# A change to a kernel

A Trainium2 kernel in raw Bass. Each change is traced through the code before it is run; then its result is given, and at the end why.

## The inputs

From the reference program:

~~~python
kernel_name = 'mk_decoder_preln_d4_seqx_r8_5f64c3'
~~~

The reference program's inputs, by name, type and shape:

~~~text
x: float32 [4, 512, 128]
ctx_1024: float32 [4, 77, 128]
mask_BxS2_bk1: bool [4, 77]
L0_attn_W_qkv: float32 [128, 2048]
L0_attn_W_z: float32 [128, 1024]
L0_attn_W_b: float32 [128, 16]
L0_attn_W_a: float32 [128, 16]
L0_attn_dt_bias: float32 [16]
L0_attn_A_log: float32 [16]
L0_attn_conv_w: float32 [2048, 4]
L0_attn_norm_w: float32 [64]
L0_attn_W_out: float32 [1024, 128]
L0_xattn_Wq: float32 [128, 128]
L0_xattn_bq: float32 [128]
L0_xattn_Wk: float32 [128, 128]
L0_xattn_bk: float32 [128]
L0_xattn_Wv: float32 [128, 128]
L0_xattn_bv: float32 [128]
L0_xattn_Wo: float32 [128, 128]
L0_xattn_bo: float32 [128]
L0_ffn_gate_w: float32 [16, 128]
L0_ffn_gate_bias: float32 [16]
L0_ffn_w1: float32 [16, 64, 128]
L0_ffn_w2: float32 [16, 128, 64]
L0_ffn_w3: float32 [16, 64, 128]
L0_ffn_ws1: float32 [64, 128]
L0_ffn_ws2: float32 [128, 64]
L0_ffn_ws3: float32 [64, 128]
L1_attn_c_attn_w: float32 [384, 128]
L1_attn_c_attn_b: float32 [384]
L1_attn_q2l_w: float32 [32, 8]
L1_attn_q2l_b: float32 [32]
L1_attn_kv2l_w: float32 [32, 8]
L1_attn_kv2l_b: float32 [32]
L1_attn_l2o_w: float32 [8, 32]
L1_attn_l2o_b: float32 [8]
L1_attn_wqk_w: float32 [32, 32]
L1_attn_wqk_b: float32 [32]
L1_attn_cproj_w: float32 [128, 128]
L1_attn_cproj_b: float32 [128]
L1_xattn_Wq: float32 [128, 128]
L1_xattn_bq: float32 [128]
L1_xattn_Wk: float32 [128, 128]
L1_xattn_bk: float32 [128]
L1_xattn_Wv: float32 [128, 128]
L1_xattn_bv: float32 [128]
L1_xattn_Wo: float32 [128, 128]
L1_xattn_bo: float32 [128]
L1_ffn_router_DE: float32 [128, 8]
L1_ffn_w1_eDF: float32 [8, 128, 352]
L1_ffn_w3_eDF: float32 [8, 128, 352]
L1_ffn_w2_eFD: float32 [8, 352, 128]
L1_ffn_ws1_DF: float32 [128, 352]
L1_ffn_ws3_DF: float32 [128, 352]
L1_ffn_ws2_FD: float32 [352, 128]
L2_attn_Wk: float32 [128, 128]
L2_attn_Wq: float32 [128, 128]
L2_attn_Wv: float32 [128, 128]
L2_attn_Wo: float32 [128, 128]
L2_attn_bo: float32 [128]
L2_attn_kln_g: float32 [8]
L2_attn_kln_b: float32 [8]
L2_attn_qln_g: float32 [8]
L2_attn_qln_b: float32 [8]
L2_xattn_Wq: float32 [128, 1024]
L2_xattn_Wkv: float32 [128, 2048]
L2_xattn_Wo: float32 [1024, 128]
L2_xattn_bo: float32 [128]
L2_ffn_Wq: float32 [128, 512]
L2_ffn_Wk: float32 [128, 512]
L2_ffn_Wv: float32 [128, 512]
L2_ffn_Wqa: float32 [128, 64]
L2_ffn_Wqb: float32 [64, 512]
L2_ffn_Wka: float32 [128, 64]
L2_ffn_Wkb: float32 [64, 512]
L2_ffn_Wg1a: float32 [128, 16]
L2_ffn_Wg1b: float32 [16, 512]
L2_ffn_bg1: float32 [512]
L2_ffn_Wg2a: float32 [128, 16]
L2_ffn_Wg2b: float32 [16, 512]
L2_ffn_bg2: float32 [512]
L2_ffn_We: float32 [128, 4]
L2_ffn_Wga: float32 [128, 64]
L2_ffn_Wgb: float32 [64, 512]
L2_ffn_norm_w: float32 [64]
L2_ffn_Wo: float32 [512, 128]
L3_attn_W_in: float32 [512, 128]
L3_attn_conv_w: float32 [256, 1, 4]
L3_attn_conv_b: float32 [256]
L3_attn_W_ssm: float32 [258, 256]
L3_attn_A_log: float32 [2]
L3_attn_D_skip: float32 [2]
L3_attn_dt_bias: float32 [2]
L3_attn_W_out: float32 [128, 256]
L3_xattn_weight: float32 [128, 128]
L3_xattn_kp_w: float32 [128, 128]
L3_xattn_kp_b: float32 [128]
L3_ffn_ln_w: float32 [128]
L3_ffn_ln_b: float32 [128]
L3_ffn_router_w: float32 [128, 8]
L3_ffn_gate_w: float32 [8, 128, 256]
L3_ffn_up_w: float32 [8, 128, 256]
L3_ffn_down_w: float32 [8, 256, 128]
L3_ffn_sh_gate: float32 [128, 256]
L3_ffn_sh_up: float32 [128, 256]
L3_ffn_sh_down: float32 [256, 128]
~~~

## The kernel

This version passes the check below. Parts that the changes do not touch are left out, as marked.

~~~python
from contextlib import ExitStack
import numpy as np
import concourse.bass as bass
from concourse import mybir
F32 = mybir.dt.float32
I32 = mybir.dt.int32
BF16 = mybir.dt.bfloat16
U8 = mybir.dt.uint8
ALU = mybir.AluOpType
ACT = mybir.ActivationFunctionType
AX = mybir.AxisListType.X
P = 128
B, T, D = 4, 512, 128
NT = T // P
S2 = 77
OUT = 7
STAGES = list(range(12))
class Core:
# ... lines 19 to 21 left out
        self.half = ctx.enter_context(ExitStack())
# ... lines 23 to 32 left out
        self.psum = ctx.enter_context(nc.psum_tensor("psum", [P, 8, 512], F32))
    def sb(self, name, shape, dt=F32):
        return self.ctx.enter_context(self.nc.sbuf_tensor(name, shape, dt))
# ... lines 36 to 39 left out
    def sem(self, name):
        s = self.half.enter_context(self.nc.semaphore(name))
        self.half_sems.append(s.num)
        return s
# ... lines 44 to 54 left out
    def bank(self, n):
        return self.psum[:, n, :]
    def warm(self, pe, count, bank=OUT):
        for _ in range(count):
            pe.matmul(self.bank(bank), self.ident_bf[:, :], self.ident_bf[:, :].unsqueeze(1).to_broadcast([P, NT, P]),
                      start=True, stop=True)
# ... lines 61 to 65 left out
class Chain:
    def __init__(self, engine, sem, count=0):
        self.engine, self.sem, self.count = engine, sem, count
    def link(self, ins):
        self.count += 1
        ins.then_inc(self.sem, 1)
        self.engine.wait_ge(self.sem, self.count)
def newton_rsqrt(dve, chain, v, y, t):
    chain.link(dve.tensor_scalar(y.bitcast(I32), v.bitcast(I32), 1, None, ALU.arith_shift_right))
    chain.link(dve.tensor_scalar(y.bitcast(I32), y.bitcast(I32), -1, 0x5F3759DF, ALU.mult, ALU.add))
    for last in (False, False, True):
        chain.link(dve.scalar_tensor_tensor(out=t, in0=y, scalar=-0.5, in1=y, op0=ALU.mult, op1=ALU.mult))
        chain.link(dve.tensor_tensor(t, t, v, ALU.mult))
        chain.link(dve.scalar_tensor_tensor(out=t if last else y, in0=t, scalar=0.5 if last else 1.5, in1=y,
                                            op0=ALU.add, op1=ALU.mult))
    chain.link(dve.tensor_tensor(y, y, t, ALU.add))
class Norm:
# ... lines 83 to 87 left out
        self.var = m.sb("norm_var", [P, NT])
        self.rstd = m.sb("norm_rstd", [P, NT])
        self.tmp = m.sb("norm_tmp", [P, NT])
        sem = m.pass_sem
        self.chain = sem("norm_chain")
# ... lines 93 to 106 left out
    def block(self, add, bias=None, keep=False, norm=True, turn=True, scale=None, shift=None, src=None, eps=1e-5):
        m, nc, u, h, k = self.m, self.m.nc, self.uses, self.turns, self.keeps
        src = m.x if src is None else src
        with nc.Block(no_gpsimd_drain=True) as block:
            @block.scalar
            def _(act):
                for half in range(2 if turn else 0):
                    act.wait_ge(self.xn_turned, 2 * h + half + 1)
                    act.activation(m.xnT[:, half * 2 * P:(half + 1) * 2 * P], m.psum[:, half, 0:2 * P], ACT.Identity,
                                   scale=1.0 if scale is None else scale,
                                   bias=0.0 if shift is None else shift)
# ... lines 118 to 166 left out
def experts_stage(m, name, w, E, inter, route, weigh_output):
# ... lines 168 to 179 left out
    with ExitStack() as ctx:
        sb = lambda n, shape, dt=F32: ctx.enter_context(nc.sbuf_tensor(f"{name}_{n}", shape, dt))
        sem = lambda n: m.sem(f"{name}_{n}")
# ... lines 183 to 185 left out
        gated = sb("gated_x", [P, 2, T])
        gate = sb("gate", [P, NT, E])
# ... lines 188 to 190 left out
        chain_sem = sem("chain")
        logits_ready = sem("logits")
        sig_ready = sem("sig")
        gate_ready = sem("gate")
        gate_turned = sem("gate_turned")
        gateT_ready = sem("gateT")
        spread_ready = sem("spread")
        gated_ready = sem("gated")
# ... lines 199 to 202 left out
        with nc.Block(no_gpsimd_drain=True) as block:
            @block.tensor
            def _(pe):
# ... lines 206 to 209 left out
                def spread(g):
# ... lines 211 to 302 left out
def route_grouped(m, lower16, lower4, bias):
    E, G = 16, 4
# ... lines 305 to 322 left out
def route_top1(m, lower):
    E = 8
# ... lines 325 to 331 left out
H = 16
HD = D // H
def cross_attention_stage(m, name, w):
    nc = m.nc
    G, R, W = 4, 4, 32
    quad = lambda r: slice(W * r, W * r + W)
    with ExitStack() as ctx:
        sb = lambda n, shape, dt=F32: ctx.enter_context(nc.sbuf_tensor(f"{name}_{n}", shape, dt))
        sem = lambda n: m.sem(f"{name}_{n}")
# ... lines 341 to 356 left out
        v_ready = sem("v")
# ... lines 358 to 369 left out
        HALF = T // 2
        with nc.Block(no_gpsimd_drain=True) as block:
# ... lines 372 to 445 left out
            def _(dve):
# ... lines 447 to 473 left out
                for half in range(2):
                    cols = slice(HALF * half, HALF * half + HALF)
# ... lines 476 to 483 left out
def causal_attention(m, name, q_of, k_of, head_of, v, ones_of, shared, mixed):
    nc = m.nc
    G, R, W, SLOTS = 4, 4, 32, 3
# ... lines 487 to 497 left out
        sb = lambda n, shape, dt=F32: ctx.enter_context(nc.sbuf_tensor(f"{name}_{n}", shape, dt))
        sem = lambda n: m.sem(f"{name}_{n}")
# ... lines 500 to 646 left out
def stage_l1_attn(m):
    nc, w = m.nc, m.weights("l1_attn")
    G, name = 4, "l1_attn"
    with ExitStack() as ctx:
        sb = lambda n, shape, dt=F32: ctx.enter_context(nc.sbuf_tensor(f"{name}_{n}", shape, dt))
        sem = lambda n: m.sem(f"{name}_{n}")
# ... lines 653 to 657 left out
        psb = lambda n, shape, dt=F32: pre.enter_context(nc.sbuf_tensor(f"{name}_{n}", shape, dt))
# ... lines 659 to 672 left out
        with nc.Block(no_gpsimd_drain=True) as block:
# ... lines 674 to 705 left out
            def _(act):
                for n in range(3):
                    act.wait_ge(qkv_psum, n + 1)
                    act.activation(qkv[:, n, :], m.bank(n), ACT.Identity,
                                   bias=w["qkv_b"][:, n:n + 1]).then_inc(qkv_ready, 1)
                for n in range(2 * G):
# ... lines 712 to 714 left out
                    act.activation(latent[:, n % 2, :], m.bank(3 + n % 2), ACT.Identity,
                                   bias=w["q2l_b" if n < G else "kv2l_b"]).then_inc(lat_ready, 1)
            @block.vector
            def _(dve):
                chain = Chain(dve, chain_sem)
                for n in range(2 * G + 1):
                    if n < 2 * G:
# ... lines 722 to 727 left out
                        if n >= G:
                            tmp = mixed[:, n - G, :]
                        else:
                            tmp = q[:, n, :]
# ... lines 732 to 747 left out
        y_ready = sem("y_ready")
# ... lines 749 to 760 left out
def stage_l2_attn(m):
    nc, w, name = m.nc, m.weights("l2_attn"), "l2_attn"
    with ExitStack() as ctx:
        sb = lambda n, shape, dt=F32: ctx.enter_context(nc.sbuf_tensor(f"{name}_{n}", shape, dt))
        sem = lambda n: m.sem(f"{name}_{n}")
# ... lines 766 to 770 left out
        psb = lambda n, shape, dt=F32: pre.enter_context(nc.sbuf_tensor(f"{name}_{n}", shape, dt))
        c = psb("centred", [P, 2, NT, D])
        sq = psb("square", [P, 2, NT, D])
        mean = psb("mean", [P, 2, NT * H])
        var = psb("var", [P, 2, NT * H])
        std = psb("std", [P, 2, NT * H])
        tmp = psb("tmp", [P, 2, NT * H])
# ... lines 778 to 783 left out
        with nc.Block(no_gpsimd_drain=True) as block:
# ... lines 785 to 802 left out
            def _(act):
# ... lines 804 to 806 left out
                for g in range(4):
                    act.activation(k[:, g, :], m.bank(4), ACT.Identity, scale=gain[:, 0, g:g + 1],
                                   bias=gain[:, 1, g:g + 1])
            @block.vector
            def _(dve):
                chain = Chain(dve, chain_sem)
# ... lines 813 to 818 left out
                spread = lambda a: a.unsqueeze(2).to_broadcast([P, NT * H, HD])
# ... lines 820 to 848 left out
def stage_l2_xattn(m):
    nc, w, name = m.nc, m.weights("l2_xattn"), "l2_xattn"
    W, J = 64, 8
    limit = 5.0 * W ** 0.5
    with ExitStack() as ctx:
        sb = lambda n, shape, dt=F32: ctx.enter_context(nc.sbuf_tensor(f"{name}_{n}", shape, dt))
        sem = lambda n: m.sem(f"{name}_{n}")
# ... lines 856 to 862 left out
        kv_psum = sem("kv_psum")
# ... lines 864 to 872 left out
        chain_sem = sem("chain")
        with nc.Block(no_gpsimd_drain=True) as block:
            @block.tensor
            def _(pe):
# ... lines 877 to 882 left out
                ins.then_inc(kv_psum, 1)
# ... lines 884 to 902 left out
                def project(j):
                    pe.wait_ge(mixed_ready, j + 1)
                    m.project(pe, mixed[:, j % 2, :], w["wo"][:, j, :], j == 0, j == J - 1).then_inc(out_done, 1)
# ... lines 906 to 917 left out
            def _(act):
                def query(j):
# ... lines 920 to 922 left out
                    act.activation(q[:, j % 2, :], m.bank(4), ACT.Copy).then_inc(q_ready, 1)
                query(0)
                for h in range(H):
# ... lines 926 to 930 left out
                    act.activation(prob[:, h % 3, :], clipped[:, h % 2, :], ACT.Exp,
                                   scale=W ** -0.5).then_inc(prob_ready, 1)
            @block.vector
            def _(dve):
                chain = Chain(dve, chain_sem)
# ... lines 936 to 944 left out
                dve.wait_ge(kv_psum, 1)
# ... lines 946 to 968 left out
        chain.link(dve.scalar_tensor_tensor(out=out, in0=src[:, i:i + T], scalar=taps[:, i:i + 1], in1=out,
                                            op0=ALU.mult, op1=ALU.add))
# ... lines 971 to 974 left out
    chain.link(act.activation(out, out, ACT.Exp, scale=-1.0))
    return act.activation(out, out, ACT.Ln, bias=1.0)
def stage_l3_attn(m):
    nc, w, name = m.nc, m.weights("l3_attn"), "l3_attn"
    NH, NS = 2, 64
    with ExitStack() as ctx:
        sb = lambda n, shape, dt=F32: ctx.enter_context(nc.sbuf_tensor(f"{name}_{n}", shape, dt))
        sem = lambda n: m.sem(f"{name}_{n}")
# ... lines 983 to 1014 left out
        y_ready = sem("y")
        chain_sem, act_chain = sem("chain"), sem("act_chain")
        last = lambda i: T - i * P
        with nc.Block(no_gpsimd_drain=True) as block:
            @block.tensor
            def _(pe):
# ... lines 1021 to 1061 left out
                for h in range(NH):
                    pe.wait_ge(y_ready, h + 1)
                    m.project(pe, y[:, h, :], w["w_out"][:, h, :], h == 0, h == NH - 1)
            @block.scalar
            def _(act):
                chain = Chain(act, act_chain)
                for c in range(NH):
                    act.wait_ge(in_psum, c + 1)
                    act.activation(xpad[:, c, 3:3 + T], m.bank(c), ACT.Copy).then_inc(x_ready, 1)
# ... lines 1071 to 1073 left out
                for c in range(NH):
                    act.wait_ge(conv_ready, c + 1)
                    act.activation(xs[:, c, :], conv[:, c, :], ACT.Silu,
                                   bias=w["conv_b"][:, c:c + 1]).then_inc(xs_ready, 1)
                act.wait_ge(ssm_psum, 1)
                act.activation(bT[:, :], m.bank(4), ACT.Copy)
                act.activation(cT[:, :], m.bank(5), ACT.Copy).then_inc(bc_ready, 1)
# ... lines 1081 to 1083 left out
                for n in range(2 * NT):
# ... lines 1085 to 1087 left out
                    act.activation(decay[:, n % 2, 0:last(n % NT)], m.psum[:, 2 * (n % 2), 0:last(n % NT)],
                                   ACT.Exp).then_inc(decay_ready, 1)
            @block.vector
            def _(dve):
                chain = Chain(dve, chain_sem)
# ... lines 1093 to 1097 left out
                dve.tensor_tensor(dt_raw[:, :, :], m.psum[:, 6, 0:NT * NH].rearrange("p (t h) -> p t h", h=NH),
                                  w["dt_bias"].unsqueeze(1).to_broadcast([P, NT, NH]), ALU.add).then_inc(dt_added, 1)
# ... lines 1100 to 1115 left out
                def output(h):
# ... lines 1117 to 1121 left out
                    dve.tensor_tensor(y[:, h, :], y[:, h, :], zs[:, h, :], ALU.mult).then_inc(y_ready, 1)
# ... lines 1123 to 1136 left out
def stage_l3_xattn(m):
    nc, w, name = m.nc, m.weights("l3_xattn"), "l3_xattn"
    with ExitStack() as ctx:
        sb = lambda n, shape, dt=F32: ctx.enter_context(nc.sbuf_tensor(f"{name}_{n}", shape, dt))
        sem = lambda n: m.sem(f"{name}_{n}")
        kernel_f = sb("kernel_f", [P, 3, 2, D])
        prod = sb("prod", [P, 2, 2, D])
        tmp = sb("tmp", [P, 2, 2, D])
# ... lines 1145 to 1149 left out
        chain_sem = sem("chain")
        with nc.Block(no_gpsimd_drain=True) as block:
# ... lines 1152 to 1169 left out
            def _(act):
# ... lines 1171 to 1173 left out
                act.activation(kernel_f[:, 2, :, :],
                               m.psum[:, 1, 0:2 * D].rearrange("p (f d) -> p f d", d=D),
                               ACT.Copy).then_inc(kernel_ready, 1)
            @block.vector
            def _(dve):
                chain = Chain(dve, chain_sem)
# ... lines 1180 to 1185 left out
                dve.tensor_tensor(tmp[:, 0, :, :], x[:, 1], kernel_f[:, 2, :, :], ALU.mult)
                chain.link(dve.tensor_tensor(tmp[:, 1, :, :], x[:, 0], kernel_f[:, 2, :, :], ALU.mult))
                dve.tensor_tensor(prod[:, 0, :, :], prod[:, 0, :, :], tmp[:, 0, :, :], ALU.subtract)
                dve.tensor_tensor(prod[:, 1, :, :], prod[:, 1, :, :], tmp[:, 1, :, :],
                                  ALU.add).then_inc(prod_ready, 1)
def stage_l2_ffn(m):
    nc, w, name = m.nc, m.weights("l2_ffn"), "l2_ffn"
    E, F, W, KD, NV = 4, 4, 64, 512, 5
    HH = 2 * F
    with ExitStack() as ctx:
        sb = lambda n, shape, dt=F32: ctx.enter_context(nc.sbuf_tensor(f"{name}_{n}", shape, dt))
        sem = lambda n: m.sem(f"{name}_{n}")
# ... lines 1198 to 1203 stand in the diff
        cmp = msb("cmp", [P, 2, NT, E, E])
        top = msb("top", [P, NT])
# ... lines 1206 to 1213 stand in the diff
        masks = msb("masks", [P, NT, 2, P])
        half_e = msb("half_e", [P, NT, E, 2])
        gk = msb("gk", [P, 2, 2, KD])
        gk_log = msb("gk_log", [P, 2, KD])
        k1 = msb("k1", [P, KD])
        k2 = msb("k2", [P, KD])
# ... lines 1220 to 1226 stand in the diff
        small = msb("small", [P, NT * F, 2 * NV])
# ... lines 1228 to 1233 stand in the diff
        low_psum = sem("low_psum")
        low_ready = sem("low")
        shifted = sem("shifted")
        logit_exp = sem("logit_exp")
        shares_ready = sem("shares")
        rows_psum = sem("rows_psum")
        rows_ready = sem("rows")
# ... lines 1241 to 1243 left out
        share_copied = sem("share_copied")
        masks_ready = sem("masks")
        chain_sem = sem("chain")
# ... lines 1247 to 1254 left out
        k_out_ready = sem("k_out")
        v_ready = sem("v_e")
# ... lines 1257 to 1261 left out
        q_e_ready = sem("q_e")
        mid_ready = sem("mid")
        att_psum = sem("att_psum")
        att_ready = sem("att")
        o_psum = sem("o_psum")
        o_read = sem("o_read")
        kv_psum = sem("kv_psum")
        scaled = sem("scaled")
        state_ready = sem("state")
        UNITS = ["k1", "v", "g1", "g2", "q1T", "k1T", "q2T", "k2", "rest0", "rest1", "k2T"]
        NU = len(UNITS)
        DVE_READS = ["g1", "g2", "k2"]
        ACT_READS = [u for u in UNITS if u not in DVE_READS]
        def read(n):
            t, name_ = n // NU, UNITS[n % NU]
            reads, s = (DVE_READS, by_dve) if name_ in DVE_READS else (ACT_READS, by_act)
            return s, t * len(reads) + reads.index(name_) + 1
        def number(t, name_):
            return NU * t + UNITS.index(name_)
        def bank(t, name_):
            return m.bank(number(t, name_) % 3)
        half_rows = lambda h: slice(W * h, W * h + W)
        tok = lambda t: slice(t * P, (t + 1) * P)
        LAST = NT - 1
        with nc.Block(no_gpsimd_drain=True) as block:
            @block.tensor
            def _(pe):
                def unit(t, name_, lhsT=None, rhs=None):
                    n = number(t, name_)
                    if n >= 3:
                        pe.wait_ge(*read(n - 3))
                    out = m.bank(n % 3)
                    x = m.xnT[:, tok(t)]
# ... lines 1295 to 1306 left out
                    else:
# ... lines 1308 to 1313 left out
                        if name_ == "rest0":
                            pe.wait_ge(*read(number(t, "g2")))
# ... lines 1316 to 1319 left out
                def sums(t, f):
                    u = F * t + f
                    if f == 0:
                        pe.wait_ge(*read(number(t, "g2")))
# ... lines 1324 to 1334 left out
                def scores(t, f):
# ... lines 1336 to 1340 left out
                    else:
                        pe.wait_ge(share_copied, 2)
# ... lines 1343 to 1348 left out
                def output(t, f):
                    u = F * t + f
                    if u >= 1:
                        pe.wait_ge(o_read, u)
                    else:
                        pe.wait_ge(share_copied, 3)
                    if t > 0:
                        pe.wait_ge(mid_ready, u - F + 1)
                        pe.wait_ge(q_e_ready, u - F + 1)
                        for n in range(NV):
                            for half in range(2):
                                rows = half_rows(half)
                                rhs = qg[rows, f % 2, 0, :] if n == 0 else q_e[rows, f % 2, n - 1, :]
                                pe.matmul(m.psum[rows, 6, 0:P], state_mid[rows, f % 2, n, :], rhs, start=n == 0,
                                          stop=n == NV - 1, skip_group_check=True)
                    pe.wait_ge(att_ready, u + 1)
                    for n in range(2):
                        for half in range(2):
                            h = 2 * f + half
                            ins = pe.matmul(m.psum[half_rows(half), 6, 0:P], v[:, t % 2, W * h:W * h + W],
                                            att[:, f % 2, half, n, :], start=t == 0 and n == 0, stop=True,
                                            skip_group_check=True)
                    ins.then_inc(o_psum, 1)
                def kv(t, f):
                    u = F * t + f
                    if t == LAST:
# ... lines 1375 to 1381 stand in the diff
                        pe.wait_ge(share_copied, 4)
                    for half in range(2):
                        h = 2 * f + half
                        cols = slice(W * h, W * h + W)
                        pe.matmul(m.psum[half_rows(half), 7, 0:W], k_out[:, t % 2, 0, cols], v[:, t % 2, cols],
                                  start=True, stop=True)
# ... lines 1388 to 1395 stand in the diff
                for t in range(NT):
                    ins = pe.matmul(m.psum[:, 5, t * E:(t + 1) * E], m.xnT[:, tok(t)], w["router"],
                                    start=True, stop=True)
                ins.then_inc(low_psum, 1)
# ... lines 1400 to 1405 left out
                m.warm(pe, 12, 6)
                pe.wait_ge(shares_ready, 2)
                for n, part in enumerate((own, share)):
                    for t in range(NT):
                        ins = pe.transpose(m.psum[0:E, 6 + n, tok(t)], part[:, t, :], m.ident)
# ... lines 1411 to 1413 left out
                pe.wait_ge(rows_ready, 2)
                for n, rows in enumerate((own_rows, share_rows)):
                    for t in range(NT):
                        ins = pe.matmul(m.psum[:, 3 + n, tok(t)], rows[:, tok(t)], rows[:, tok(t)], start=True, stop=True)
# ... lines 1418 to 1453 left out
            def _(act):
                chain = Chain(act, gk_abs)
                def take(t, name_, out, func=ACT.Copy, scale=1.0):
                    act.wait_ge(unit_psum, number(t, name_) + 1)
                    act.activation(out, bank(t, name_), func, scale=scale).then_inc(by_act, 1)
                flat = lambda a: a.rearrange("p f s -> p (f s)")
                def keys(t):
                    if t >= 1:
# ... lines 1462 to 1468 stand in the diff
                def gates(t):
                    if t >= 1:
                        act.wait_ge(*read(number(t - 1, "g2")))
                    for j, name_ in enumerate(("g1", "g2")):
                        act.wait_ge(unit_psum, number(t, name_) + 1)
                        ins = act.activation(gk_log[:, j, :], bank(t, name_), ACT.Abs)
                    chain.link(ins)
                    act.activation(gk_log[:, :, :], gk_log[:, :, :], ACT.Exp, scale=-1.0).then_inc(gk_exp, 1)
                    act.wait_ge(gk_exp, t + 1)
                    act.activation(gk_log[:, :, :], gk_log[:, :, :], ACT.Ln, bias=1.0).then_inc(gk_logged, 1)
                def turned(t, name_, out, scale=1.0):
# ... lines 1480 to 1482 left out
                    take(t, name_, flat(out), scale=scale)
                def softened(t):
                    act.wait_ge(*read(number(t, "k2")))
                    act.activation(k2[:, :], k2[:, :], ACT.Exp).then_inc(k2_exp, 1)
                def rests(t):
                    if t >= 2:
                        act.wait_ge(kv_psum, F * (t - 1))
                    for n in range(2):
                        take(t, f"rest{n}", k_out[:, t % 2, n, :], ACT.Exp, 1.0 / 16)
                def exponentials(t, f):
# ... lines 1493 to 1496 left out
                    for sign, out, done in ((-1.0 / 16, kg, kg_exp), (1.0 / 16, qg, None)):
                        ins = act.activation(out[:, f % 2, :, :], m.psum[:, 3, 0:2 * P].rearrange("p (n s) -> p n s", s=P),
                                             ACT.Exp, scale=sign)
                        if done is not None:
                            ins.then_inc(done, 1)
                    act.activation(small[:, u, :], m.psum[:, 3, 2 * P:2 * P + 2 * NV], ACT.Exp,
                                   scale=1.0 / 16).then_inc(sums_read, 1)
                def copy_out(t, f):
                    act.wait_ge(o_psum, F * t + f + 1)
                    act.activation(outT[:, f, tok(t)], m.psum[:, 6, 0:P], ACT.Copy).then_inc(o_read, 1)
                act.wait_ge(low_psum, 1)
                act.activation(low_a[:, :], m.bank(3), ACT.Copy).then_inc(low_ready, 1)
                act.wait_ge(low_psum, 2)
                act.activation(low_b[:, :], m.bank(4), ACT.Identity, bias=w["one_rows"]).then_inc(low_ready, 1)
                act.wait_ge(shifted, 1)
                act.activation(logit[:, :, :], logit[:, :, :], ACT.Exp).then_inc(logit_exp, 1)
                keys(0)
                gates(0)
# ... lines 1515 to 1521 stand in the diff
                for e in range(E):
                    act.wait_ge(share_psum, e + 1)
                    act.activation(share_all[:, e, :], m.psum[:, 4 + e, 0:T - P], ACT.Copy).then_inc(share_copied, 1)
                rests(0)
                turned(0, "k2T", kT[:, 0, 1, :, :])
                for t in range(NT):
                    more = t < LAST
# ... lines 1529 to 1553 left out
            def _(pool):
                over_tiles = lambda a: a.unsqueeze(1).to_broadcast([P, NT, P])
                pool.memset(state[:, :, :, :], 0.0)
                pool.tensor_copy(masks[:, :, 0, :], over_tiles(m.const["upto"][:, 0:P]))
                pool.wait_ge(shares_ready, 1)
# ... lines 1559 to 1573 stand in the diff
                    if f == 0:
# ... lines 1575 to 1580 stand in the diff
                        pool.wait_ge(mid_ready, u - F + 1)
                        pool.tensor_tensor(state[:, f, :, :], state[:, f, :, :],
# ... lines 1583 to 1600 stand in the diff
                heads = lambda a: a.rearrange("p (h d) -> p h d", d=W)
                over = lambda a: a.unsqueeze(2).to_broadcast([P, HH, W])
                def gates(t):
                    if t >= 2:
                        dve.wait_ge(sums_psum, F * (t - 1))
                        dve.wait_ge(unit_psum, number(t - 2, "rest1") + 1)
# ... lines 1607 to 1611 left out
                def lessened(t):
                    dve.wait_ge(unit_psum, number(t, "k2") + 1)
                    if t >= 1:
                        dve.wait_ge(unit_psum, number(t - 1, "k2T") + 1)
# ... lines 1616 to 1625 left out
                def ends(t):
                    dve.wait_ge(k2_ready, t + 1)
                    for n, k in ((0, k1), (1, k2)):
                        dve.wait_ge(*read(number(t, f"rest{n}")))
                        dve.tensor_tensor(k_out[:, t % 2, n, :], k_out[:, t % 2, n, :], k[:, :],
                                          ALU.mult).then_inc(k_out_ready, 1)
                def queries(t, f):
# ... lines 1633 to 1635 left out
                    if f == 0:
                        dve.wait_ge(*read(number(t, "q2T")))
                    dve.tensor_tensor(qg[:, s, :, :], qg[:, s, :, :], qT[:, t % 2, :, f, :], ALU.mult).then_inc(q_ready, 1)
                    if t > 0:
                        if u >= F + 2:
                            dve.wait_ge(o_psum, u - 1)
                        dve.wait_ge(state_ready, u - F + 1)
                        dve.tensor_tensor(state_mid[:, s, :, :], state[:, f, :, :],
# ... lines 1644 to 1649 stand in the diff
                def masked(t, f):
                    u = F * t + f
                    dve.wait_ge(att_psum, u + 1)
                    if u >= 2:
                        dve.wait_ge(o_psum, u - 1)
# ... lines 1655 to 1659 left out
                def carry(t, f):
                    u = F * t + f
                    if t == LAST:
                        return
                    dve.wait_ge(kv_psum, u + 1)
                    new = m.psum[:, 7, 0:NV * W].rearrange("p (n v) -> p n v", v=W)
# ... lines 1666 to 1683 left out
                dve.tensor_tensor(share[:, :, :], share[:, :, :], over_e(top[:, :]), ALU.mult).then_inc(shares_ready, 1)
# ... lines 1685 to 1690 left out
                dve.tensor_tensor(after_same[:, :, :], by_tiles(3), over_tiles(m.const["after"]),
                                  ALU.mult).then_inc(same_ready, 1)
# ... lines 1693 to 1698 left out
                for t in range(NT):
                    more = t < LAST
# ... lines 1701 to 1713 left out
                    masked(t, 3)
                    if more:
                        normalised(t + 1)
                    carry(t, 2)
                    if more:
# ... lines 1719 to 1780 stand in the diff
    HV, W, F, L = 16, 64, 4, 6
    C = 16
    ORDER = list(range(4, 8)) + list(range(4)) + list(range(8, 16))
    PAIRS = NT * F
    NEWTON = 12
    with ExitStack() as ctx:
        sb = lambda n, shape, dt=F32: ctx.enter_context(nc.sbuf_tensor(f"{name}_{n}", shape, dt))
        sem = lambda n: m.sem(f"{name}_{n}")
        v = sb("v", [P, NT, HV * W])
        mid = ExitStack()
        msb = lambda n, shape, dt=F32: mid.enter_context(nc.sbuf_tensor(f"{name}_{n}", shape, dt))
# ... lines 1792 to 1800 left out
        psb = lambda n, shape, dt=F32: pre.enter_context(nc.sbuf_tensor(f"{name}_{n}", shape, dt))
# ... lines 1802 to 1834 left out
        tok = lambda t: slice(t * P, (t + 1) * P)
        with nc.Block(no_gpsimd_drain=True) as block:
            @block.tensor
            def _(pe):
# ... lines 1839 to 1858 left out
                def spread(i):
# ... lines 1860 to 1899 left out
            def _(act):
# ... lines 1901 to 1907 left out
                for n in range(C + 4):
                    if n < C:
# ... lines 1910 to 1912 left out
                        act.activation(conv[:, n % 2, :], m.bank(n % 2), ACT.Copy,
                                       scale=w["conv_w"][:, ORDER[n], 3:4]).then_inc(tap_ready, 1)
# ... lines 1915 to 1921 left out
                    if n == NEWTON + 1:
                        act.wait_ge(rs_turned, 1)
                        act.activation(rsT[:, :], m.psum[0:HV, 6, :], ACT.Copy).then_inc(rsT_ready, 1)
                    if n >= 11 and n - 11 < 8:
                        i = n - 11
                        act.wait_ge(v_turned, i + 1)
                        act.activation(v[:, :, i * P:(i + 1) * P], by_tile(m.bank(2 + i % 2)),
                                       ACT.Copy).then_inc(v_copied, 1)
                act.activation(a_exp[:, :], w["a_log"], ACT.Exp)
                act.activation(g_log[:, :, :], g_log[:, :, :], ACT.Ln).then_inc(logged, 1)
                for f in range(F):
                    act.wait_ge(k_turned, f + 1)
                    act.activation(k[:, :, tok(f)], by_tile(m.bank(2 + f % 2)), ACT.Copy).then_inc(k_copied, 1)
# ... lines 1935 to 2036 left out
        add_psum = sem("add")
# ... lines 2038 to 2056 left out
        with nc.Block(no_gpsimd_drain=True) as block:
# ... lines 2058 to 2204 left out
            def _(act):
                def prep(n, pairs):
                    for p in pairs:
# ... lines 2208 to 2216 left out
                        for i in range(2):
                            ins = act.activation(decay[:, p % 2, i, :], decay[:, p % 2, i, :], ACT.Copy,
                                                 scale=beta[:, t, h + i:h + i + 1])
                        ins.then_inc(decay_ready, 1)
                def ks(n, pairs):
                    if n < 2:
                        return
                    for p in pairs:
# ... lines 2225 to 2229 left out
                        for i in range(2):
                            ins = act.activation(qs[:, p, i, :], m.psum[:, 6 + half, P + W * i:P + W * i + W], ACT.Copy,
                                                 scale=e_g[:, t, h + i:h + i + 1])
                        ins.then_inc(qs_ready, 1)
                def corrected(n, pairs):
# ... lines 2235 to 2242 left out
                    for p in pairs:
                        t, f, half, rows, h = place(n, p)
                        u = unit(n, p)
                        if t < NT - 1:
# ... lines 2247 to 2249 left out
                            for i in range(2):
                                ins = act.activation(u_end[:, p, i, :], u_[:, p, i, :], ACT.Copy,
                                                     scale=e_end[:, t, h + i:h + i + 1])
# ... lines 2253 to 2261 left out
                def corner(n):
                    if n == 0:
                        act.wait_ge(cleared, 1)
                    for p in range(4):
                        act.wait_ge(xx_psum, at(n, L, p))
                        act.activation(solved[TOP, n % 2, p, :, W:P],
                                       m.psum[TOP, p, 256:384].rearrange("p (i t) -> p i t", i=2), ACT.Copy,
                                       scale=-1.0).then_inc(corner_ready, 1)
# ... lines 2270 to 2455 left out
        square = sb("square", [P, 2, HV * W])
        var = sb("var", [P, NT * HV])
        rms = sb("rms", [P, NT * HV])
        tmp = sb("tmp", [P, NT * HV])
# ... lines 2460 to 2462 left out
        square_ready = sem("square")
        y_ready = sem("y")
        y_turned = sem("y_turned")
        yT_ready = sem("yT")
        end_chain = sem("end_chain")
        with nc.Block(no_gpsimd_drain=True) as block:
            @block.tensor
            def _(pe):
# ... lines 2471 to 2478 left out
                for n in range(2 * NT):
                    t, half = divmod(n, 2)
                    pe.wait_ge(y_ready, t + 1)
# ... lines 2482 to 2490 left out
            def _(act):
                for n in range(2 * NT):
                    t, half = divmod(n, 2)
                    act.wait_ge(z_psum, n + 1)
                    if t >= 2:
                        act.wait_ge(y_ready, t - 1)
                    act.activation(z[:, t % 2, 512 * half:512 * half + 512], m.bank(n % 2),
                                   ACT.Silu).then_inc(z_ready, 1)
                for n in range(2 * NT):
                    t, half = divmod(n, 2)
                    act.wait_ge(y_turned, n + 1)
                    act.activation(yT[:, 4 * half:4 * half + 4, tok(t)],
                                   m.bank(2 + n % 2).rearrange("p (c s) -> p c s", s=P), ACT.Copy,
                                   scale=w["norm_w"]).then_inc(yT_ready, 1)
            @block.gpsimd
            def _(pool):
                for t in range(NT):
                    if t >= 2:
                        pool.wait_ge(end_chain, t - 1)
                    pool.tensor_tensor(square[:, t % 2, :], v[:, t, :], v[:, t, :], ALU.mult).then_inc(square_ready, 1)
            @block.vector
            def _(dve):
                chain = Chain(dve, end_chain)
                for t in range(NT):
                    dve.wait_ge(square_ready, t + 1)
# ... lines 2516 to 2519 left out
                for t in range(NT):
# ... lines 2521 to 2524 left out
                    dve.tensor_tensor(v[:, t, :], v[:, t, :], z[:, t % 2, :], ALU.mult).then_inc(y_ready, 1)
# ... lines 2526 to 2537 left out
def program(nc, x_in, context, context_mask, x_out, packed, places):
    with ExitStack() as ctx:
# ... lines 2540 to 2561 left out
        m.const = weights("const")
        m.ident = m.const["ident"]
# ... lines 2564 to 2588 left out
        with nc.Fori(0, B) as b:
# ... lines 2590 to 2592 left out
            with nc.Block(no_gpsimd_drain=True) as block:
# ... lines 2594 to 2603 left out
                def _(pe):
                    pe.wait_ge(ctx_loaded, 32)
                    pe.transpose(m.psum[:, 0, 0:S2], ctx_rows[:, :], m.ident[0:S2, 0:S2]).then_inc(ctx_turned, 1)
# ... lines 2607 to 2669 left out
def constants():
    i = np.arange(P)
    lower = lambda n: np.broadcast_to(np.tril(np.ones((n, n)), -1), (P, n, n)).astype(np.float32)
    spread = lambda e, rows: np.stack([np.repeat(np.eye(e, dtype=np.float32)[:, g * (P // rows):(g + 1) * (P // rows)], rows, axis=1)
# ... lines 2674 to 2710 left out
def tiles_of(a, rows=P):
    n = -(-a.shape[0] // rows)
    out = np.zeros((P, n, a.shape[1]), np.float32)
    for t in range(n):
        part = a[t * rows:(t + 1) * rows]
        out[:part.shape[0], t] = part
    return out
# ... lines 2718 to 2727 left out
    const = dict(constants())
# ... lines 2729 to 2786 left out
            ("wv", g("Wkv")[:, 1024:].reshape(P, 2, 512)), ("wo", tiles_of(g("Wo")))]
# ... lines 2788 to 2800 left out
        (k, const[k]) for k in ("forward", "inverse", "kernel_re", "kernel_re2", "kernel_im")]
def pack_l2_ffn(i, const):
    g = lambda n: i[f"L2_ffn_{n}"]
    low_b, up_b, one = (np.zeros(s, np.float32) for s in ((P, P), (P, 512), (P, 1)))
    for row, a, b, bias in ((0, "Wga", "Wgb", None), (64, "Wg1a", "Wg1b", "bg1"), (96, "Wg2a", "Wg2b", "bg2")):
        rank = g(a).shape[1]
        low_b[:, row:row + rank] = g(a)
        up_b[row:row + rank] = g(b)
        if bias:
            up_b[row + rank] = g(bias)
# ... lines 2811 to 2817 stand in the diff
    rep = lambda a: np.broadcast_to(a[None], (P, a.shape[0]))
    return [("qkv", g("W_qkv").reshape(P, 16, P)), ("z", g("W_z")), ("ba", np.concatenate([g("W_b"), g("W_a")], axis=1)),
            ("dt_bias", rep(g("dt_bias"))), ("a_log", rep(g("A_log"))), ("conv_w", tiles_of(g("conv_w"))),
            ("norm_w", np.tile(g("norm_w"), 2)[:, None]), ("out", tiles_of(g("W_out"))),
            ("levels", np.concatenate([const["levels"][:64, :6, :64]] * 2)), ("ident_blocks", np.tile(np.eye(64, dtype=np.float32), (2, 1))), ("spread", const["spread16"])]
OWN = ("levels", "spread8", "spread16", "forward", "inverse", "kernel_re", "kernel_re2", "kernel_im")
# ... lines 2824 to 2847 left out
~~~

## The check

Each version is built for the chip and then run in the instruction-level simulator with its race detector on. The run must end, and the outputs must be finite and agree with the reference within bounds. A version can fail by a data race, a semaphore race, a deadlock, NaN or inf, wrong values, a read of memory that it has not written, or a refusal by the build. The simulator fills memory that was never written with NaN and refuses most reads of bytes that still belong to an earlier tile. The race detector takes semaphore waits and drains, with what follows from them, as order. Queue order serves between TensorE's matmuls and transposes, except in the row-tile case below; on another engine it does not order a compute instruction's write after an earlier compute instruction's read, whatever the distance. It also counts as data races, when nothing orders them, two engines on one PSUM bank and 32-partition quadrant, reads included; two matmuls from different row tiles of one tiling mode into one bank and quadrant; and two Pool instructions in which different Q7 cores both read or both write the same 16 partitions, the cores being counted from each operand's start partition. A wait on an engine's compute instruction covers its earlier compute instructions. Most reads of SBUF or PSUM bytes last written under another tensor's name are refused, padding included.

## Change 1, to the kernel above

~~~diff
--- before.py
+++ after.py
@@ -1198,6 +1198,7 @@
         low_a = sb("low_a", [P, T])
         low_b = sb("low_b", [P, T])
         outT = sb("outT", [P, F, T])
+        squareT = sb("squareT", [P, F, T])
         mid = ExitStack()
         msb = lambda n, shape, dt=F32: mid.enter_context(nc.sbuf_tensor(f"{name}_{n}", shape, dt))
         logit = msb("logit", [P, NT, E])
@@ -1206,8 +1207,6 @@
         rank = msb("rank", [P, NT, E])
         own = msb("own", [P, NT, E])
         share = msb("share", [P, NT, E])
-        own_rows = msb("own_rows", [E, T])
-        share_rows = msb("share_rows", [E, T])
         share_all = msb("share_all", [P, E, T - P])
         mid_same = msb("mid_same", [P, NT, P])
         after_same = msb("after_same", [P, NT, P])
@@ -1220,7 +1219,7 @@
         k2_top = msb("k2_top", [P, HH])
         k2_sum = msb("k2_sum", [P, HH])
         v = msb("v", [P, 2, KD])
-        v_e = msb("v_e", [P, E, KD])
+        v_e = msb("v_e", [P, 2, E, P])
         qT = msb("qT", [P, 2, 2, F, P])
         kT = msb("kT", [P, 2, 2, F, P])
         k_out = msb("k_out", [P, 2, 2, KD])
@@ -1228,6 +1227,7 @@
         qg = msb("qg", [P, 2, 2, P])
         kg = msb("kg", [P, 2, 2, P])
         q_e = msb("q_e", [P, 2, E, P])
+        own_rows, share_rows = (q_e[0:E, n, :, :].rearrange("p e s -> p (e s)") for n in range(2))
         att = msb("att", [P, 2, 2, 2, P])
         state = msb("state", [P, F, NV, W])
         state_mid = msb("state_mid", [P, 2, NV, W])
@@ -1375,7 +1375,7 @@
                         return
                     if f == 0:
                         pe.wait_ge(k_out_ready, 2 * (t + 1))
-                        pe.wait_ge(v_ready, t + 1)
+                    pe.wait_ge(v_ready, u + 1)
                     if u >= 1:
                         pe.wait_ge(state_ready, u)
                     else:
@@ -1388,8 +1388,8 @@
                     for half in range(2):
                         h = 2 * f + half
                         cols = slice(W * h, W * h + W)
-                        ins = pe.matmul(m.psum[half_rows(half), 7, W:NV * W], k_out[:, t % 2, 1, cols], v_e[:, :, cols],
-                                        start=True, stop=True)
+                        ins = pe.matmul(m.psum[half_rows(half), 7, W:NV * W], k_out[:, t % 2, 1, cols],
+                                        v_e[:, f % 2, :, half_rows(half)], start=True, stop=True)
                     ins.then_inc(kv_psum, 1)
                 pe.matmul(m.bank(3), w["low_a"], m.xnT[:, :], start=True, stop=True).then_inc(low_psum, 1)
                 pe.matmul(m.bank(4), w["low_b"], m.xnT[:, :], start=True, stop=True).then_inc(low_psum, 1)
@@ -1462,7 +1462,7 @@
                         act.wait_ge(k_out_ready, 2 * t)
                     if t >= 2:
                         act.wait_ge(o_psum, F * (t - 1))
-                        act.wait_ge(v_ready, t - 1)
+                        act.wait_ge(v_ready, F * (t - 1))
                         act.wait_ge(kv_psum, F * (t - 1))
                     take(t, "k1", k1[:, :])
                     take(t, "v", v[:, t % 2, :])
@@ -1515,7 +1515,7 @@
                 turned(0, "q1T", qT[:, 0, 0, :, :], W ** -0.5)
                 for n, rows in enumerate((own_rows, share_rows)):
                     act.wait_ge(rows_psum, n + 1)
-                    act.activation(rows[:, :], m.psum[0:E, 6 + n, :], ACT.Copy).then_inc(rows_ready, 1)
+                    act.activation(rows, m.psum[0:E, 6 + n, :], ACT.Copy).then_inc(rows_ready, 1)
                 turned(0, "k1T", kT[:, 0, 0, :, :])
                 turned(0, "q2T", qT[:, 0, 1, :, :], W ** -0.5)
                 softened(0)
@@ -1559,15 +1559,18 @@
                 pool.tensor_tensor(half_e[:, :, :, :], own[:, :, :].unsqueeze(3).to_broadcast([P, NT, E, 2]),
                                    m.const["half_all"].unsqueeze(1).unsqueeze(1).to_broadcast([P, NT, E, 2]),
                                    ALU.mult).then_inc(masks_ready, 1)
-                def values(t):
-                    pool.wait_ge(*read(number(t, "v")))
-                    if t == 0:
+                def values(t, f):
+                    if t == LAST:
+                        return
+                    u = F * t + f
+                    if f == 0:
+                        pool.wait_ge(*read(number(t, "v")))
+                    if u == 0:
                         pool.wait_ge(shares_ready, 2)
-                    else:
-                        pool.wait_ge(kv_psum, F * t)
-                    for e in range(E):
-                        ins = pool.tensor_scalar(v_e[:, e, :], v[:, t % 2, :], share[:, t, e:e + 1], None, ALU.mult)
-                    ins.then_inc(v_ready, 1)
+                    if u >= 2:
+                        pool.wait_ge(kv_psum, u - 1)
+                    pool.tensor_tensor(v_e[:, f % 2, :, :], v[:, t % 2, tok(f)].unsqueeze(1).to_broadcast([P, E, P]),
+                                       share[:, t, :].unsqueeze(2).to_broadcast([P, E, P]), ALU.mult).then_inc(v_ready, 1)
                 def keys(t, f):
                     u = F * t + f
                     pool.wait_ge(kg_exp, u + 1)
@@ -1575,6 +1578,9 @@
                         pool.wait_ge(*read(number(t, "k2T")))
                     pool.tensor_tensor(kg[:, f % 2, :, :], kg[:, f % 2, :, :], kT[:, t % 2, :, f, :],
                                        ALU.mult).then_inc(k_ready, 1)
+                def squares(t, f):
+                    pool.wait_ge(o_read, F * t + f + 1)
+                    pool.tensor_tensor(squareT[:, f, tok(t)], outT[:, f, tok(t)], outT[:, f, tok(t)], ALU.mult)
                 def scale(t, f):
                     u = F * t + f
                     if 0 < t < LAST:
@@ -1583,18 +1589,22 @@
                                            small[:, u, 1:2 * NV:2].unsqueeze(2).to_broadcast([P, NV, W]),
                                            ALU.mult).then_inc(scaled, 1)
                 for t in range(NT):
-                    if t == 0:
-                        values(t)
                     keys(t, 0)
-                    if t > 0 and t < LAST:
-                        values(t)
                     keys(t, 1)
+                    values(t, 0)
                     scale(t, 0)
                     keys(t, 2)
+                    values(t, 1)
                     scale(t, 1)
                     keys(t, 3)
+                    values(t, 2)
                     scale(t, 2)
+                    squares(t, 0)
+                    values(t, 3)
                     scale(t, 3)
+                    squares(t, 1)
+                    squares(t, 2)
+                    squares(t, 3)
             @block.vector
             def _(dve):
                 chain = Chain(dve, chain_sem)
@@ -1644,6 +1654,8 @@
                                           small[:, u, 0:2 * NV:2].unsqueeze(2).to_broadcast([P, NV, W]),
                                           ALU.mult).then_inc(mid_ready, 1)
                         dve.wait_ge(q_ready, u + 1)
+                        if u == F:
+                            dve.wait_ge(share_copied, E)
                         dve.tensor_tensor(q_e[:, s, :, :], share_all[:, :, tok(t - 1)],
                                           qg[:, s, 1, :].unsqueeze(1).to_broadcast([P, E, P]),
                                           ALU.mult).then_inc(q_e_ready, 1)
@@ -1719,62 +1731,82 @@
                         ends(t + 1)
                     carry(t, 3)
         mid.close()
-        square = sb("square", [P, 2, T])
-        rms = sb("rms", [P, F, T])
+        var = sb("var", [P, NT, HH])
+        rms = sb("rms", [P, NT, HH])
+        tmp = sb("tmp", [P, NT, HH])
+        rmsT = sb("rmsT", [HH, T])
         gate = sb("gate", [P, 2, T])
         y = sb("y", [P, 2, T])
-        square_ready = sem("square")
         var_psum = sem("var")
-        rms_ready = sem("rms")
-        normed = sem("normed")
+        rms_turned = sem("rms_turned")
+        rmsT_ready = sem("rmsT")
+        rms_spread = sem("rms_spread")
         gate_psum = sem("gate_psum")
         gate_ready = sem("gate")
-        y_ready = sem("y")
+        gated = sem("gated")
+        y_ready = sem("y_ready")
         y_used = sem("y_used")
         end_chain = sem("end_chain")
         with nc.Block(no_gpsimd_drain=True) as block:
             @block.tensor
             def _(pe):
+                for t in range(NT):
+                    for f in range(F):
+                        ins = pe.matmul(m.psum[:, 0, HH * t + 2 * f:HH * t + 2 * f + 2], squareT[:, f, tok(t)],
+                                        m.const["halves_rows"], start=True, stop=True)
+                ins.then_inc(var_psum, 1)
                 for f in range(F):
-                    pe.wait_ge(square_ready, f + 1)
-                    pe.matmul(m.bank(f), m.const["blocks"], square[:, f % 2, :], start=True,
-                              stop=True).then_inc(var_psum, 1)
+                    if f >= 2:
+                        pe.wait_ge(gate_ready, f - 1)
+                    pe.matmul(m.bank(4 + f % 2), w["up_b"][0:64, tok(f)], low_b[0:64, :], start=True,
+                              stop=True).then_inc(gate_psum, 1)
+                m.warm(pe, 4, 6)
+                pe.wait_ge(end_chain, 13)
+                for t in range(NT):
+                    ins = pe.transpose(m.psum[0:HH, 1, tok(t)], rms[:, t, :], m.ident)
+                ins.then_inc(rms_turned, 1)
+                m.warm(pe, 4, 6)
+                pe.wait_ge(rmsT_ready, 1)
                 for f in range(F + 1):
                     if f < F:
                         if f >= 2:
-                            pe.wait_ge(gate_ready, f - 1)
-                        pe.matmul(m.bank(4 + f % 2), w["up_b"][0:64, tok(f)], low_b[0:64, :], start=True,
-                                  stop=True).then_inc(gate_psum, 1)
+                            pe.wait_ge(y_ready, f - 1)
+                        pe.matmul(m.bank(2 + f % 2), w["spread"][0:HH, f, :], rmsT[:, :], start=True,
+                                  stop=True).then_inc(rms_spread, 1)
                     if f >= 1:
                         pe.wait_ge(y_ready, f)
                         m.project(pe, y[:, (f - 1) % 2, :], w["wo"][:, f - 1, :], f == 1, f == F).then_inc(y_used, 1)
             @block.scalar
             def _(act):
-                chain = Chain(act, end_chain)
-                for f in range(F):
-                    if f >= 2:
-                        act.wait_ge(var_psum, f - 1)
-                    act.activation(square[:, f % 2, :], outT[:, f, :], ACT.Square).then_inc(square_ready, 1)
-                act.wait_ge(var_psum, F)
-                chain.link(act.activation(rms[:, :, :], m.psum[:, 0:F, :], ACT.Ln, scale=1.0 / W, bias=w["eps"]))
-                act.activation(rms[:, :, :], rms[:, :, :], ACT.Exp, scale=-0.5).then_inc(rms_ready, 1)
                 for f in range(F):
                     act.wait_ge(gate_psum, f + 1)
                     if f >= 2:
-                        act.wait_ge(y_ready, f - 1)
+                        act.wait_ge(gated, f - 1)
                     act.activation(gate[:, f % 2, :], m.bank(4 + f % 2), ACT.Silu).then_inc(gate_ready, 1)
+                    if f == 1:
+                        act.wait_ge(rms_turned, 1)
+                        act.activation(rmsT[:, :], m.psum[0:HH, 1, :], ACT.Copy).then_inc(rmsT_ready, 1)
             @block.vector
             def _(dve):
-                dve.wait_ge(rms_ready, 1)
+                chain = Chain(dve, end_chain)
+                dve.wait_ge(var_psum, 1)
+                chain.link(dve.tensor_scalar(var[:, :, :], m.psum[:, 0, 0:NT * HH].rearrange("p (t h) -> p t h", h=HH),
+                                             1.0 / W, 1e-5, ALU.mult, ALU.add))
+                newton_rsqrt(dve, chain, var[:, :, :], rms[:, :, :], tmp[:, :, :])
+                def weighed(f):
+                    dve.wait_ge(gate_ready, f + 1)
+                    dve.scalar_tensor_tensor(out=outT[:, f, :], in0=outT[:, f, :], scalar=w["norm_w"],
+                                             in1=gate[:, f % 2, :], op0=ALU.mult, op1=ALU.mult).then_inc(gated, 1)
+                weighed(0)
+                weighed(1)
                 for f in range(F):
-                    dve.scalar_tensor_tensor(out=rms[:, f, :], in0=outT[:, f, :], scalar=w["norm_w"],
-                                             in1=rms[:, f, :], op0=ALU.mult, op1=ALU.mult).then_inc(normed, 1)
-                dve.wait_ge(normed, F)
-                for f in range(F):
-                    dve.wait_ge(gate_ready, f + 1)
+                    dve.wait_ge(rms_spread, f + 1)
+                    dve.wait_ge(gated, f + 1)
                     if f >= 2:
                         dve.wait_ge(y_used, f - 1)
-                    dve.tensor_tensor(y[:, f % 2, :], rms[:, f, :], gate[:, f % 2, :], ALU.mult).then_inc(y_ready, 1)
+                    dve.tensor_tensor(y[:, f % 2, :], outT[:, f, :], m.bank(2 + f % 2), ALU.mult).then_inc(y_ready, 1)
+                    if f + 2 < F:
+                        weighed(f + 2)
     return None
 def stage_l0_attn(m):
     nc, w, name = m.nc, m.weights("l0_attn"), "l0_attn"
@@ -2811,7 +2843,7 @@
             one[row + rank] = 1.0
     return [("low_a", np.concatenate([g("Wqa"), g("Wka")], axis=1)), ("low_b", low_b), ("one_rows", one),
             ("up_a", np.concatenate([g("Wqb"), g("Wkb")])), ("up_b", up_b), ("wq", g("Wq")), ("wk", g("Wk")),
-            ("wv", g("Wv")), ("router", g("We")), ("wo", tiles_of(g("Wo"))), ("eps", np.full((P, 1), 1e-5, np.float32)),
+            ("wv", g("Wv")), ("router", g("We")), ("wo", tiles_of(g("Wo"))), ("spread", const["spread16"][:, 0:4]),
             ("norm_w", np.tile(g("norm_w"), 2)[:, None])]
 def pack_l0_attn(i, const):
     g = lambda n: i[f"L0_attn_{n}"]
~~~

### Trace

1. Hunks in order.
- 1198: `squareT` [P, F, T] is allocated outside `mid`.
- 1206: the tensors `own_rows` and `share_rows` go.
- 1220: `v_e` becomes [P, 2, E, P].
- 1228: `own_rows` and `share_rows` become views of `q_e[0:E, n]`.
- 1375/1388: `kv` waits `v_ready` per unit and reads `v_e[:, f % 2, :, half_rows(half)]`.
- 1462: the wait becomes `v_ready` ≥ F*(t-1). 1515: `rows[:, :]` becomes `rows`.
- 1559–1594: Pool `values(t, f)`, new `squares`, new loop order.
- 1644: a `share_copied` wait before the first `q_e` write.
- 1719: the closing block is rewritten, with banks 0 to 7 and new semaphores.
- 2811: `eps` leaves, `spread` [16, 4, 128] comes.

2. Space inside `mid`: `squareT` adds 4*512*4 = 8192 bytes. The two row tensors give back 2*2048, and `v_e` falls from 8192 to 4096. The net is 0. After `mid.close()` the old `square` (4096) and `rms` (8192) become three tensors of 128 bytes, `rmsT` of 2048 and `squareT` of 8192, which is less. The `l2_ffn` pack gains about 2 KiB a partition; the layout of the weight region is left out.

3. Does `q_e` overwrite rows still needed? The rows are written under the name `q_e`, 4 partitions by 4*128 = 512 columns, which is T. PE reads them for `same` and later for the share broadcasts. ScalarE increments `share_copied` only after `share_psum`, and the skill on TensorE states that matmuls complete in program order. At u = 4, DVE waits `share_copied` ≥ 4; u = 5 follows behind that wait. Closed by `dve.wait_ge(share_copied, E)`.

4. `v_e` by hand. u = 0 waits for v and `shares_ready` 2, and writes slot 0. u = 1 writes slot 1. u = 2 waits `kv_psum` 1, so slot 0 has been read. u = 11 waits `kv_psum` 10, so unit 9 has left slot 1. `kv` waits `v_ready` u + 1, at most 12, and `values` runs for t = 0..2, giving 12. The columns agree: `tok(f)` begins at 128f, which is 64*(2f), and `half_rows(half)` selects 64 of 128. The moving operand is [128, 4, 64], 256 columns, equal to W:NV*W.

5. Reuse of v: ScalarE at t = 2 waits `v_ready` 4, and at t = 3 waits 8. Those are all units of tiles 0 and 1. Closed by `act.wait_ge(v_ready, F * (t - 1))`.

6. Can the new Pool order deadlock? `values(t, 0)` now stands behind `keys(t, 1)`, and `keys(t+1, 0)` behind `squares(t, 3)`, which needs `o_read` 4t+4. A cycle needs PE to place `kv(t,0)` before `sums(t,1)`, or `scores(t+1,0)` before `output(t,3)`. The PE and ScalarE main loops are left out. DVE's printed tail has `masked(t, 3)` before `carry(t, 2)` and `carry(t, 3)` before the next tile, which fits a safe order. No cycle is shown.

7. Reads of `squares`: `copy_out(t, f)` writes `outT[:, f, tok(t)]` and increments `o_read`. Pool waits F*t+f+1, so the read is ordered. All 16 pieces of `squareT` are written. Who waits for those writes? The line `pool.tensor_tensor(squareT[:, f, tok(t)], ...)` has no `then_inc`.

8. For t = 0 and t = 1, later Pool instructions carry increments: `keys` of the following tiles gives `k_ready`, and `scale` gives `scaled`. In the last tile, Pool runs `keys(3,3)`, then `squares(3,0)`, `squares(3,1)`, `squares(3,2)`, `squares(3,3)`. `values` returns at LAST and `scale` works only for 0 < t < LAST. After `keys(3,3)` no Pool instruction in this block has an increment, so no semaphore covers the last four squares.

9. The consumer is in the next block. PE begins with `pe.matmul(m.psum[:, 0, ...], squareT[:, f, tok(t)], m.const["halves_rows"], ...)`, with no wait before it. At t = 3 it reads exactly those four pieces. Only the block's end stands between them, and the block is `nc.Block(no_gpsimd_drain=True)`. As the argument is named, Pool is not drained there.

10. Would a meeting of sequencers at the block's end suffice? The Trainium skill, on PSUM, says that an increment on a sequencer-only instruction is no sign that earlier engine instructions have completed; the increment has to ride on the producer or on a drain. The check likewise takes only semaphore waits and drains, with what follows from them, as order between engines. So the Pool writes of `squareT` at t = 3 and the PE reads are unordered. ScalarE and DVE ends are not excepted by this argument; Pool's is.

11. A second pair has the same gap: Pool reads `outT[:, f, tok(3)]` in those squares, and DVE's `weighed` later writes `outT[:, f, :]` in place. DVE's `var_psum` wait covers PE and what PE had waited for, and PE never waited for these Pool squares. The removed code squared on ScalarE and signalled by `square_ready`, which PE waited for; that wait left with it.

12. The rest of the closing block. The chain is 1 + 2 + 9 + 1 = 13 links, matching `pe.wait_ge(end_chain, 13)`. Four transposes [128, 8] go to bank 1, ScalarE copies to `rmsT`, and PE waits `rmsT_ready`. Gate banks 4 and 5 are reused behind `gate_ready` f-1, and gate slots behind `gated` f-1. Spread banks 2 and 3 are reused behind `y_ready` f-1, and y slots behind `y_used` f-1.

13. Its progress: DVE does weighed 0 and 1, y0, weighed 2, y1, weighed 3, y2, y3. ScalarE's gate 2 waits `rms_turned`, whose PE work follows four gate matmuls that need only `gate_ready` 2. No cycle. Row h of `rmsT` is head h. The expected `spread` picks rows 2f and 2f+1; its stacking, the shape of `halves_rows` and the definition of the latter are left out. The arithmetic, mean times 1/64 plus 1e-5 and the inverse root, agrees with the former Ln/Exp path.

14. Weighing: slots, counts and banks hold. The main open access is the last tile's `squareT`, written by Pool without an increment and read by PE across a block that leaves Pool undrained. The race detector should report it on any schedule, unless the block's closing barrier still completes Pool's work by a means not printed. The possible deadlock in hidden loop order ranks below. Forecast: a data race on `squareT`, with `outT` behind it.

Verdict before the run: it fails with a data race (chance of passing: 42 in 100).

### Result

The version failed with a data race.

~~~text
RaceCondition: Single-core race (core 0)
READ(l2_ffn_squareT) without proper synchronization with prior op WRITE(l2_ffn_squareT) which is Pool instruction #339, but this READ is only synchronized with Pool instructions through #338.
Prior Instruction I-12568 :  PL TensorTensor wait:S[l2_ffn_o_read]>=13 out=[dt.float32@l2_ffn_squareT_set+384:[[2048, 128], [1, 128]]] in=[dt.float32@l2_ffn_outT_set+384:[[2048, 128], [1, 128]], dt.float32@l2_ffn_outT_set+384:[[2048, 128], [1, 128]]] op=AluOpType.mult 
Current Instruction I-12910 :  PE Matmult out=[dt.float32@psum_set+24:[[4096, 128], [1, 2]]] in=[dt.float32@w_const_set+2050:[[3680, 128], [1, 2]], dt.float32@l2_ffn_squareT_set+384:[[2048, 128], [1, 128]]] start_tensor_calc=True stop_tensor_calc=True tile_size=(128, 128) tile_position=(0, 0) 
~~~

## Trying a fix

Steps 8 to 11 already found this fault. Pool #339 is `squares(3, 0)`: it waits `l2_ffn_o_read` ≥ 13 and writes `squareT` from column 384; the PE matmul, writing `psum` from column 24, reads it. PE's order reaches only #338. `outT` has the same gap.

~~~diff
--- before.py
+++ after.py
@@ -1243,4 +1243,5 @@
         share_psum = sem("share_psum")
         share_copied = sem("share_copied")
+        squares_ready = sem("squares")
         masks_ready = sem("masks")
         chain_sem = sem("chain")
@@ -1581,5 +1582,6 @@
                 def squares(t, f):
                     pool.wait_ge(o_read, F * t + f + 1)
-                    pool.tensor_tensor(squareT[:, f, tok(t)], outT[:, f, tok(t)], outT[:, f, tok(t)], ALU.mult)
+                    pool.tensor_tensor(squareT[:, f, tok(t)], outT[:, f, tok(t)], outT[:, f, tok(t)],
+                                       ALU.mult).then_inc(squares_ready, 1)
                 def scale(t, f):
                     u = F * t + f
@@ -1751,4 +1753,5 @@
             @block.tensor
             def _(pe):
+                pe.wait_ge(squares_ready, NT * F)
                 for t in range(NT):
                     for f in range(F):
~~~

Pool runs `squares` for every t and f, so `squares_ready` ends at 16 = NT * F, and PE waits for all 16 before its first read. DVE waits `var_psum` before `weighed`, so Pool's reads of `outT` also precede the overwrite. Each square needs only `o_read`, and nothing in the first block waits for the new count. One more semaphore must fit. A second fault in the rewritten closing block could still show; its printed counts and banks hold. Chance of passing: 86 in 100.

The patched version passed the check.

The run confirms that one count of 16 closes both the `squareT` pair and, through `var_psum`, the `outT` pair; the patched version was not run on a chip. The patch cures the fault and keeps the whole change. It gives up only the start of the earlier products before the last square. The forecast's "Each square needs only `o_read`" leaves out the Pool instructions ahead, such as `keys(t, 3)`, which have waits of their own.

## Why change 1 failed

What decides the case is the check's rule that only semaphore waits and drains, with what follows from them, are order between engines. Before the change ScalarE squared, incremented `square_ready`, and PE waited for it.

A chip would be exposed too (not run): the Trainium skill's overview calls unsynchronised access to the same memory a real hazard, and Pool and PE run independent instruction streams.

The trace in hindsight. The forecast before the first run was right. Steps 8 and 9 decided it, and both hold. The recounted values hold as well: 13 chain links, at most 12 for `v_ready`, zero net bytes while `mid` is open (`squareT` itself lies outside it).

Step 6 names too few orders as the ones a cycle needs: `values(t, 1)` stands behind `keys(t, 2)`, so `kv(t, 1)` before `sums(t, 2)` would close one too. That step rested on left-out PE and ScalarE loops; the patched version keeps the Pool order and passes, so no deadlock arises there.

The result settles the doubt kept in step 14, whether the block's end completes Pool's work: the checker does not count it as doing so. The `spread` and `halves_rows` contents in step 13 were also unseen, and the pass bears them out. Step 13's "mean times 1/64" is a slip: `1.0 / W` scales the sum of squares that PE leaves in PSUM, and that product is the mean. The second pair, in step 11, was a real gap; the same wait closes it in the patched version.

To carry over. When work moves to Pool in a block opened with `no_gpsimd_drain=True` and another engine reads the result in a later block, find the increment or drain that covers the last trip's writes and the wait through which the reader is ordered after them, since the increments that cover earlier trips may come from the next trip, or from calls that do nothing on the last one.
